# A change to a kernel

A Trainium2 kernel in raw Bass. Each change is traced through the code before it is run; then its result is given, and at the end why.

## The inputs

From the reference program:

~~~python
kernel_name = 'mk_prb_d2_jaxref_r8_5f08c1'
~~~

The reference program's inputs, by name, type and shape:

~~~text
L0_attn_x: float32 [1, 2048, 256]
L0_attn_Wqk: float32 [256, 256]
L0_attn_bqk: float32 [256]
L0_attn_Wv: float32 [256, 256]
L0_attn_bv: float32 [256]
L0_attn_Wu: float32 [256, 256]
L0_attn_bu: float32 [256]
L0_attn_Wo: float32 [256, 256]
L0_attn_bo: float32 [256]
L0_attn_ln_g: float32 [256]
L0_attn_ln_b: float32 [256]
L0_ffn_router_weight: float32 [8, 256]
L0_ffn_sh_gate: float32 [1024, 256]
L0_ffn_sh_up: float32 [1024, 256]
L0_ffn_sh_down: float32 [256, 1024]
L0_ffn_r_gate: float32 [128, 256]
L0_ffn_r_up: float32 [128, 256]
L0_ffn_r_down: float32 [256, 128]
L1_attn_W_q: float32 [256, 256]
L1_attn_W_dkv: float32 [64, 256]
L1_attn_W_uk: float32 [256, 64]
L1_attn_W_uv: float32 [256, 64]
L1_attn_W_o_w: float32 [256, 256]
L1_attn_W_o_b: float32 [256]
L1_ffn_gate_w: float32 [704, 256]
L1_ffn_up_w: float32 [704, 256]
L1_ffn_down_w: float32 [256, 704]
L1_ffn_gate_s: float32 [704]
L1_ffn_up_s: float32 [704]
L1_ffn_down_s: float32 [256]
~~~

## The kernel

This version passes the check below. Parts that the changes do not touch are left out, as marked.

~~~python
from contextlib import ExitStack
import concourse.bass as bass
from concourse import mybir
F32 = mybir.dt.float32
F32R = mybir.dt.float32r
BF16 = mybir.dt.bfloat16
ALU = mybir.AluOpType
ACT = mybir.ActivationFunctionType
AX_X = mybir.AxisListType.X
P = 128
T = 2048
D = 256
HEADS = 16
DH = D // HEADS
BLK = 512
NB = T // BLK
TPB = BLK // P
KD = D // P
INTER = 1024
MS = INTER // P
M0 = MS + 1
NR = 8
LAT = 64
M1 = 6
EPS = 1e-5
PAIRS = HEADS // 2
STACK = 3 * DH
QK_SCALE = 1.0 / DH ** 0.5
HI, LO = 0, 1
PASSES = ((HI, HI), (HI, LO), (LO, HI))
NEG = -1e30
RIGHT = "right"
LEADS, LAG = (8, 10, 12, 16), 3
STAGED = 16 * 6
NSTK = 4
RAW1 = KD * 512 + KD * 264 + KD * D + 2 * KD * M0 * P + M0 * D
RAW2 = KD * D + KD * 2 * LAT + 2 * D + 2 * KD * M1 * P + M1 * D + KD * D
def tally(plan, signals):
    count, table = {}, {}
    for step in plan:
        for name, n in signals[step[0]]:
            count[name] = count.get(name, 0) + n
            table[name, step] = count[name]
    return table
def stage1_plan():
    plan = [("ln", 0), ("w", 0), ("w", 1), ("T", 0, 0), ("T", 0, 1), ("wp", 2), ("proj", 0), ("w", 3), ("proj", 1),
            ("proj", 2), ("w", 4), ("proj", 3), ("w", 5), ("xb", 0)]
    for b in range(NB):
        for i in range(TPB):
            if b and i:
                plan.append(("proj", TPB * b + i))
            plan += [("ffn", b, 2 * i), ("ffn", b, 2 * i + 1)]
            if i == 1 and b + 1 < NB:
                plan += [("ln", b + 1), ("xb", b + 1)]
        if b + 1 < NB:
            plan += [("T", b + 1, 0), ("ffn", b, MS), ("comb", b), ("kv", b), ("T", b + 1, 1)]
            plan += [("proj", TPB * (b + 1))]
            plan += [("down", TPB * b + i) for i in range(TPB)]
    b = NB - 1
    plan.remove(("ffn", b, 2 * TPB - 1))
    plan += [("kv", b), ("qT", 0, 0), ("ffn", b, 2 * TPB - 1), ("kvx",), ("qT", 0, 1), ("ffn", b, MS), ("comb", b)]
    plan += [("out", 0, 0), ("out", 0, 1)] + [("down", TPB * b + i) for i in range(3)]
    plan += [("oT", 0, 0), ("down", T // P - 1), ("oT", 0, 1), ("wo", 0, 0), ("wo", 0, 1), ("ln2", 0), ("into2",)]
    return plan
SIGNALS1 = {
    "into2": [("ones_set", 2), ("vv_set", 2)], "into3": [("slot_zero", 5)], "spare": [("slot_zero", 5)],
    "w": [("w_hi", 1), ("w_lo", 1)],
    "wp": [("w_hi", 1), ("wp_lo", 1)],
    "ln": [("stats", TPB), ("aggr", TPB), ("vareps", 1), ("rstd", 1), ("ln_done", TPB)],
    "xb": [("xb_done", 1)],
    "T": [("T_done", 1), ("T_hi", 1), ("T_lo", 1)],
    "proj": [("proj_done", 1), ("z_done", 2), ("top_done", 1), ("zrelu", 1), ("act_z", 2), ("q_done", 1), ("zt", 1), ("quv", 2)],
    "ffn": [("gu_done", 1), ("tanh_done", 1), ("w_done", 1), ("h_raw", 1), ("h_hi", 1), ("h_lo", 1)],
    "kv": [("kv_done", 1)],
    "comb": [("gap", 1), ("egap", 1), ("comb_step", 3)],
    "down": [("down_done", 1), ("routed", 1), ("res_done", 1)],
}
def stage2_plan():
    def chain(b):
        return {"qT": [("qT", b, 0)], "qT'": [("qT", b, 1)], "out": [("out", b, 0)], "out'": [("out", b, 1)],
                "oT": [("oT", b, 0)], "oT'": [("oT", b, 1)], "wo": [("wo", b, 0)],
                "wo'": [("wo", b, 1), ("ln2", b), ("xb2", b)], "xT": [("xT", b, 0)], "xT'": [("xT", b, 1)]}
    plan = [("xb2", 0), ("xT", 0, 0), ("w2", 0), ("xT", 0, 1), ("w2", 1), ("w2", 2), ("w2", 3), ("w2s",), ("w2p", 5), ("w2", 4)]
    for b in range(NB):
        nxt = chain(b + 1) if b + 1 < NB else dict.fromkeys(chain(0), [])
        plan += [("q", b, 0)] + nxt["qT"]
        if b == 0:
            plan += [("w2d",), ("w2", 6), ("w2p", 7)]
        plan += [("f1", b, 0), ("q", b, 1), ("st", b, 0)] + nxt["qT'"]
        plan += [("f1", b, 1), ("c", b)] + nxt["out"] + nxt["out'"]
        plan += [("f1", b, 2), ("v", b, 0), ("f1", b, 3), ("k", b, 0)] + nxt["oT"] + [("f1", b, 4), ("k", b, 1)]
        plan += [("st", b, 1)] + nxt["oT'"] + [("f1", b, 5)] + nxt["wo"] + nxt["wo'"] + [("v", b, 1)]
        if b == NB - 2:
            plan += [("spare",), ("ld", 0, 0), ("ld", 0, 1)]
        plan += [("d1", b, 0)]
        plan += nxt["xT"] + [("d1", b, 1)] + nxt["xT'"]
    return plan
SIGNALS2 = {
    "w2": [("w2_hi", 1), ("w2_lo", 1)],
    "w2p": [("w2_hi", 1), ("w2p_lo", 1)],
    "w2s": [("scaled", 2)],
    "w2d": [("down_scaled", 1)],
    "kvx": [("kv_raw", 1), ("kv_hi", 1), ("kv_lo", 1), ("ln_halved", 2)],
    "qT": [("T2_done", 1), ("T2_hi", 1), ("T2_lo", 1)],
    "oT": [("T2_done", 1), ("T2_hi", 1), ("T2_lo", 1)],
    "xT": [("T2_done", 1), ("T2_hi", 1), ("T2_lo", 1)],
    "out": [("nat_done", 1), ("o_stats", 2), ("o_aggr", 2), ("o_eps", 1), ("o_rstd", 1), ("o_centred", 1),
            ("o_norm", 2), ("o_gate", 1), ("nat_free", 1)],
    "wo": [("nat_done", 1), ("nat_free", 1)],
    "ln2": [("stats2", TPB), ("aggr2", TPB), ("vareps2", 1), ("rstd2", 1), ("ln2_done", TPB)],
    "xb2": [("xb2_done", 1)],
    "q": [("col_done", 1), ("col_hi", 1), ("col_lo", 1)],
# ... lines 113 to 119 left out
def stage3_plan():
    steps = [(j, p) for j in range(NB) for p in range(PAIRS)]
    maxima, ends, begins, turn = [], [], [], []
    for n, s in enumerate(steps):
        begins.append(len(maxima))
        if n < NSTK:
            maxima.append(("ld", *s))
        for n, unit in enumerate((i, c, e) for i in range(TPB) for c in range(s[0] + 1) for e in range(2)):
            maxima.append(("mx", *s, *unit))
            if n == 3:
                maxima += turn
        turn = [("mt", *s)]
        maxima.append(("mr", *s))
        ends.append(len(maxima) + 6)
    maxima += turn
    plan, done, products, extras = [], 0, [], []
    for n, s in enumerate(steps):
        count = TPB * (s[0] + 1)
        for kt in range(count):
            after = ends[n + 1] - ends[n] if n + 1 < len(steps) else 0
            goal = min(len(maxima), ends[n] + LEADS[s[0]] + kt * after // count)
            if n + NSTK < len(steps):
                goal = min(goal, begins[n + NSTK])
            goal = max(done, goal)
            half = max((done + goal) // 2, min(goal, ends[n]))
            plan += maxima[done:half]
            plan.append(("sxd" if kt >= TPB * s[0] else "sx", *s, kt))
            if kt == count - 1 and n + NSTK < len(steps):
                plan.append(("ld", *steps[n + NSTK]))
            plan += maxima[half:goal]
            done = goal
            products.append(("pv", *s, kt))
            if len(products) > LAG:
                step = products.pop(0)
                plan.append(step)
                if step[3] == TPB * (step[1] + 1) - 1:
                    plan.append(("cx", *step[1:3]))
                    extras.append(("ct", *step[1:3]))
                    if step[2] == PAIRS - 1:
                        extras += [(kind, step[1], i) for i in range(TPB) for kind in ("fa", "fb")]
                elif extras:
                    plan.append(extras.pop(0))
    plan += products + extras
    plan += [("cx", *steps[-1]), ("ct", *steps[-1]), ("fa", NB - 1, 0)]
    for i in range(TPB):
        plan += [("fa", NB - 1, i + 1)] * (i + 1 < TPB) + [("fz", NB - 1, i)]
    return plan
def whole_plan():
    plan2, plan3 = stage2_plan(), stage3_plan()
    loads = [s for s in plan3 if s[0] == "ld" and s[1] == 0 and s[2] < NSTK]
    first = [("sxd", 0, 0, kt) for kt in range(TPB)]
    plan3 = [s for s in plan3 if s not in loads + first]
    cut = plan3.index(("mx", 0, 2, 0, 0, 0))
    head, plan3 = plan3[:cut], plan3[cut:]
    b = NB - 1
    take = lambda n: [head.pop(0) for _ in range(min(n, len(head)))]
    HOOKS = [("q", b, 1), ("f1", b, 0), ("f1", b, 1), ("f1", b, 2), ("c", b), ("v", b, 0), ("f1", b, 3), ("k", b, 0),
             ("f1", b, 4), ("k", b, 1), ("f1", b, 5), ("v", b, 1)]
    plan = []
    for s in plan2:
        if s == ("d1", b, 1):
            plan.append(first[0])
        plan.append(s)
        if s in HOOKS:
            plan += take(2)
        if s == ("v", b, 1):
            plan += take(len(head))
    return stage1_plan() + plan + [("into3",)] + loads[2:] + first[1:] + plan3
SIGNALS3 = {
    "ld": [],
    "mx": [("mx_done", 1), ("mx_red", 1)],
    "mr": [("m_all", 1)],
    "mt": [("m_turned", 1), ("m_neg", 1)],
    "sx": [("s_done", 1), ("p_exp", 1)],
    "sxd": [("s_done", 1), ("p_exp", 1), ("p_masked", 1)],
    "pv": [("pv_done", 1)],
    "cx": [("cx_out", 1)],
    "ct": [("cx_turned", 1), ("cx_rden", 1), ("cx_norm", 2)],
    "fa": [("fin_turned", 1), ("fin_hi", 1), ("fin_lo", 1)],
    "fb": [("fin_done", 1), ("fin_sum", 1)],
    "fz": [("fin_done", 1), ("fin_sum", 1)],
}
def build(nc, A, out):
    plan3 = stage3_plan()
    plan = whole_plan()
    at = tally(plan, {**SIGNALS1, **SIGNALS2, **SIGNALS3})
    def before(step, kinds, n=1):
        where = plan.index(step) if step else len(plan)
        for s in reversed(plan[:where]):
            if s[0] in kinds:
                n -= 1
                if n == 0:
                    return s
        return None
    ctx = ExitStack()
    with ctx:
        def sb(name, shape, dt=F32, scope=ctx, side=None):
            return scope.enter_context(nc.sbuf_tensor(name, shape, dt, side=side))
# ... lines 218 to 243 left out
        bo0 = sb("bo0", [P, D], F32, s1)
        xT1 = sb("xT1", [P, 2, KD, BLK], F32R, s1)
        z = sb("z", [P, 2, 776], F32, s1)
        zr = sb("zr", [P, 2, D], F32, s1)
        ez = sb("ez", [P, 2, D], F32, s1)
        tz = sb("tz", [P, 2, 2 * D], F32, s1)
        vn = sb("vn", [P, 2, TPB, D], F32, s1)
        tg1 = sb("tg1", [P, 2, BLK], F32, s1)
        hr1 = sb("hr1", [P, 2, BLK], F32, s1)
        raw1 = sb("raw1", [P, RAW1], F32, raw_scope)
        raw_scope.close()
        hT1 = sb("hT1", [P, 2, M0, BLK], F32R, s1)
        top = sb("top", [P, T // P, 8], F32, s1)
        gate = sb("gate", [P, 4, T // P], F32, s1)
# ... lines 258 to 274 left out
        bo1 = sb("bo1", [P, D], F32, s2)
        xT2 = sb("xT2", [P, 2, KD, BLK], F32R, s2)
        cT = sb("cT", [P, 2, BLK], F32R, s2)
        tg2 = sb("tg2", [P, 2, BLK], F32, s2)
        hr2 = sb("hr2", [P, 2, BLK], F32, s2)
        raw2 = sb("raw2", [P, RAW2], F32, raw2_scope)
        raw2_scope.close()
        qks = sb("qks", [P, 2, 2, BLK], F32R, s2)
        hT2 = sb("hT2", [P, 2, M1, BLK], F32R, s2)
        s2.close()
        s12.close()
        early = ExitStack()
        ks01 = sb("ks01", [P, 2, T], F32R, early, RIGHT)
        qs02 = sb("qs02", [P, 3, 2, BLK], F32R, early, RIGHT)
        cmask = sb("cmask", [P, BLK], F32, early, RIGHT)
        junk = sb("junk", [P, 2, BLK], BF16, early, RIGHT)
        mT = sb("mT", [2 * TPB, 2, P], F32R, early, RIGHT)
        mxp = sb("mxp", [P, 2, 2 * TPB, NB], F32, early, RIGHT)
        mall = sb("mall", [P, 2, 2 * TPB], F32, early, RIGHT)
        pr = sb("pr", [P, 4, 2, BLK], F32, early, RIGHT)
        ks23 = sb("ks23", [P, 2, T], F32R, s23)
        qs3 = sb("qs3", [P, 2, BLK], F32R, s23)
        ks = [ks01[:, 0, :], ks01[:, 1, :], ks23[:, 0, :], ks23[:, 1, :]]
        qs = [qs02[:, 0], qs02[:, 1], qs02[:, 2], qs3[:]]
        cxT = sb("cxT", [P, 2, 2 * P], F32, s23)
        rden = sb("rden", [P, 2, 2, 4], F32, s23)
        cx = sb("cx", [P, 2, TPB, D], F32, s23)
        fT = sb("fT", [P, 2, 2, KD, P], F32R, s23)
        yo = sb("yo", [P, 2, D], F32, s23)
        s23.close()
        early.close()
        bank = [ctx.enter_context(nc.psum_tensor(f"bank{i}", [P, 512], F32)) for i in range(4)]
        pairA = ctx.enter_context(nc.psum_tensor("pairA", [P, 2, 512], F32))
        pairB = ctx.enter_context(nc.psum_tensor("pairB", [P, 2, 512], F32))
        gu = [pairA, pairB]
        scr_q = nc.dram_tensor("scr_q", [HEADS, STACK + 1, T], F32, kind="Internal").ap()
        scr_k = nc.dram_tensor("scr_k", [HEADS, STACK + 1, T], F32, kind="Internal").ap()
        names = {n for sig in (SIGNALS1, SIGNALS2, SIGNALS3) for v in sig.values() for n, _ in v}
        names |= {"x_first", "x_rest", "z_bias_in", "qv_in", "gate_up_in", "down_in", "const_in", "mhalf_set",
                  "small2_in", "large2_in", "vec2_in", "ones_set", "ones_stored", "vv_set", "cmask_in", "ident_in", "slot_zero"}
        names |= {f"staged{b}{which}" for b in range(NB) for which in range(2)}
        names |= {f"stack_in{i}" for i in range(NSTK)} | {f"{n}{i}" for n in ("m_row", "fin_stored") for i in range(2)}
        S = {n: ctx.enter_context(nc.semaphore(n)) for n in sorted(names)}
        def wait(eng, name, step):
            eng.wait_ge(S[name], at[name, step])
        def wait_stacks(eng, j, p):
            s = j * PAIRS + p
            eng.wait_ge(S[f"stack_in{s % NSTK}"], 64 * (s // NSTK + 1))
        def wait_row(eng, s):
            eng.wait_ge(S[f"m_row{s % 2}"], 32 * (s // 2 + 1))
        def last(kind):
            return before(None, (kind,))
        def stage1_over(eng):
            for name, kinds in (("down_done", "down"), ("kv_done", "kv"), ("res_done", "down"), ("h_hi", "ffn"),
                                ("h_lo", "ffn"), ("act_z", "proj"), ("quv", "proj"), ("q_done", "proj"), ("egap", "comb")):
                wait(eng, name, last(kinds))
        def stage2_over(eng):
            for name, kinds in (("nat_done", "d1"), ("nat_free", "d1"), ("col_lo", "k"), ("T2_hi", "xT"), ("T2_lo", "xT"),
                                ("h2_hi", "f1"), ("h2_lo", "f1"), ("o_gate", "out")):
                wait(eng, name, last(kinds))
            for which in range(2):
                eng.wait_ge(S[f"staged{NB - 1}{which}"], STAGED)
        def product(pe, out, lhsT, rhs, n, start=True, stop=True):
            steps = [(k, a, b) for k in range(n) for a, b in PASSES]
            for i, (k, a, b) in enumerate(steps):
                mm = pe.matmul(out, lhsT(a, k), rhs(b, k), start=start and i == 0, stop=stop and i == len(steps) - 1)
            return mm
        def tiles(i, w=P):
            return slice(i * w, (i + 1) * w)
        def landing(raw, shapes):
            at, views = 0, []
            for k, n in shapes:
                views.append(raw[:, at:at + k * n].rearrange("p (k n) -> p k n", k=k))
                at += k * n
            return views
        split1 = [wqv, wur, wg, wup, wdn, wo0]
        raw1v = landing(raw1, [(t.shape[2], t.shape[3]) for t in split1])
# ... lines 352 to 358 left out
        def halves2(i):
            if i in (2, 3):
                return raw2v[i][0:LAT, 0, :], split2[i][:, HI, :], split2[i][:, LO, :]
            return raw2v[i], split2[i][:, HI], split2[i][:, LO]
        bank_kv, bank_T, bank_n = bank[0], bank[1], bank[2:4]
# ... lines 364 to 367 left out
        turn_of = {"down": "down_done", "mx": "mx_done", "fz": "fin_done"}
        def nat_bank(step):
            return None if step[0] == "proj" else (at[turn_of.get(step[0], "nat_done"), step] - 1) % 2
        nat_users = {}
        holder = [None, None]
        for s in plan:
            if s[0] in nat_free:
                mine = (0, 1) if nat_bank(s) is None else (nat_bank(s),)
                nat_users[s] = [h for i, h in enumerate(holder) if i in mine and h]
                for i in mine:
                    holder[i] = s
        def wait_nat(pe, step):
            for user in nat_users[step]:
                wait(pe, nat_free[user[0]], user)
        def wait_shared(pe, step):
            prev = before(step, tuple(shared_free))
            if prev:
                wait(pe, shared_free[prev[0]], prev)
        block = ctx.enter_context(nc.Block())
        @block.sync
        def _(sp):
# ... lines 389 to 402 left out
            for i in range(8):
                to = raw2v[i][0:LAT, 0, :] if i in (2, 3) else raw2v[i]
                source = A[source2[i]] if i in (2, 3) else A[source2[i]].rearrange("(k p) n -> p k n", p=P)
                sp.dma_start(to, source).then_inc(S[arrived2[i][0]], 16)
            sp.dma_start(gs1[:], A["gate_s1"]).then_inc(S["vec2_in"], 16)
            sp.dma_start(us1[:], A["up_s1"]).then_inc(S["vec2_in"], 16)
            sp.dma_start(ds1[:], A["down_s1"].partition_broadcast(P)).then_inc(S["vec2_in"], 16)
            sp.dma_start(bo1[:], A["b_o1"].partition_broadcast(P)).then_inc(S["vec2_in"], 16)
            sp.wait_ge(S["ones_set"], 2)
            for c in range(T // P):
                sp.dma_start(scr_k[:, STACK, tiles(c)], ones_row[:, 1, :]).then_inc(S["ones_stored"], 16)
                sp.dma_start(scr_q[:, STACK, tiles(c)], ones_row[:, 0, :]).then_inc(S["ones_stored"], 16)
            out_v = out.rearrange("(n p) d -> p n d", p=P)
            for step in plan:
                if step[0] == "st":
                    _, b, which = step
                    wait(sp, "col_lo", (("q", "k")[which], b, 1))
                    scratch, parts = ((scr_q, (HI, HI, LO)), (scr_k, (HI, LO, HI)))[which]
                    for hf in range(2):
                        for r, part in enumerate(parts):
                            sp.dma_start(scratch[hf * 8:(hf + 1) * 8, tiles(r, DH), tiles(b, BLK)],
                                         qks[:, part, hf, :].bitcast(F32)).then_inc(S[f"staged{b}{which}"], 16)
                elif step[0] == "ld":
                    _, j, p = step
                    s = j * PAIRS + p
                    if p == 0:
                        for which in range(2):
                            sp.wait_ge(S[f"staged{j}{which}"], STAGED)
                    if s == 0:
                        sp.wait_ge(S["ones_stored"], 2 * 16 * (T // P))
                        wait(sp, "o_gate", last("out"))
                        sp.dma_start(cmask[:], A["causal"]).then_inc(S["cmask_in"], 16)
                    if s < NSTK:
                        sp.wait_ge(S["slot_zero"], (2, 4, 6, 10)[s])
                    else:
                        jj, pp = divmod(s - NSTK, PAIRS)
                        wait(sp, "s_done", ("sxd", jj, pp, TPB * (jj + 1) - 1))
                    for e in range(2):
                        sp.dma_start(ks[s % NSTK][64 * e:64 * e + STACK + 1, 0:(j + 1) * BLK].bitcast(F32),
                                     scr_k[2 * p + e, :, 0:(j + 1) * BLK]).then_inc(S[f"stack_in{s % NSTK}"], 16)
                        sp.dma_start(qs[s % NSTK][64 * e:64 * e + STACK + 1, e, :].bitcast(F32),
                                     scr_q[2 * p + e, :, tiles(j, BLK)]).then_inc(S[f"stack_in{s % NSTK}"], 16)
                elif step[0] == "mt":
                    _, j, p = step
                    s = j * PAIRS + p
                    wait(sp, "m_neg", step)
                    for e in range(2):
                        sp.dma_start(qs[s % NSTK][64 * e + STACK:64 * e + STACK + 1, e, :].bitcast(F32),
                                     mT[TPB * e:TPB * (e + 1), s % 2, :].bitcast(F32)).then_inc(S[f"m_row{s % 2}"], 16)
                elif step[0] in ("fb", "fz"):
                    _, j, i = step
                    wait(sp, "fin_sum", step)
                    sp.dma_start(out_v[:, TPB * j + i, :], yo[:, i % 2, :]).then_inc(S[f"fin_stored{i % 2}"], 16)
            for parity in range(2):
                sp.wait_ge(S[f"fin_stored{parity}"], 16 * (T // P // 2))
        @block.tensor
        def _(pe):
            def turn(psum, src, i):
                return pe.transpose(psum, src, ident[:])
            pe.wait_ge(S["ident_in"], 16)
            scores = 0
            for step in plan:
                kind = step[0]
                if kind == "into2":
                    stage1_over(pe)
                elif kind == "into3":
                    stage2_over(pe)
                    wait(pe, "w2p_lo", ("w2p", 7))
                elif kind == "T":
# ... lines 472 to 474 left out
                    for i in range(TPB):
                        mm = turn(bank_T[:, tiles(i)], xn1[:, i, tiles(k)], i)
                    mm.then_inc(S["T_done"], 1)
                elif kind == "proj":
                    n = step[1]
# ... lines 480 to 484 left out
                    lhs = lambda a, k: xT1[:, a, k, tiles(i)]
                    product(pe, bank_n[0][:], lhs, lambda a, k: wqv[:, a, k, :], KD)
                    product(pe, bank_n[1][:, 0:264], lhs, lambda a, k: wur[:, a, k, :], KD).then_inc(S["proj_done"], 1)
                elif kind == "ffn":
                    _, b, m = step
# ... lines 490 to 495 left out
                    rhs = lambda a, k: xT1[:, a, k, :]
                    product(pe, gu[f % 2][:, 0, :], lambda a, k: wg[:, a, k, tiles(m)], rhs, KD)
                    product(pe, gu[f % 2][:, 1, :], lambda a, k: wup[:, a, k, tiles(m)], rhs, KD).then_inc(S["gu_done"], 1)
                elif kind == "kv":
                    b = step[1]
                    for i in range(TPB):
# ... lines 502 to 504 left out
                        for hf in range(2):
                            mm = pe.matmul(bank_kv[:, tiles(hf)], qn[:, n, tiles(hf)], vn[:, b % 2, i, tiles(hf)],
                                           start=(n == 0 and hf == 0), stop=(n == T // P - 1), skip_group_check=True)
                    mm.then_inc(S["kv_done"], 1)
                elif kind == "down":
                    n = step[1]
# ... lines 511 to 519 left out
                elif kind in ("qT", "oT", "xT"):
# ... lines 521 to 526 left out
                    for i in range(TPB):
                        src = qn[:, TPB * b + i, tiles(k)] if kind == "qT" else on[:, i, tiles(k)]
                        mm = turn(bank_T[:, tiles(i)], src, i)
                    mm.then_inc(S["T2_done"], 1)
                elif kind in ("out", "wo", "v", "d1"):
                    _, b, pair = step
# ... lines 533 to 546 left out
                    for t in range(2):
                        i = 2 * pair + t
                        lhs = lambda a, k: qT2[:, a, k, tiles(i)]
                        if kind == "out":
                            for hf in range(2):
                                mm = product(pe, o[:, t * D + hf * P:t * D + hf * P + P],
                                             lambda a, k: qT2[:, a, hf, tiles(i)], lambda a, k: kvb[:, a, hf, :], 1)
                        elif kind == "wo":
                            mm = product(pe, o[:, tiles(t, D)], lhs, lambda a, k: wo0[:, a, k, :], KD)
                        elif kind == "v":
                            mm = product(pe, o[:, tiles(t, D)], lambda a, k: cT[0:LAT, a, tiles(i)],
                                         lambda a, k: wv1[:, a, :], 1)
                        else:
                            mm = product(pe, o[:, tiles(t, D)], lambda a, m: hT2[:, a, m, tiles(i)],
                                         lambda a, m: wd1[:, a, m, :], M1)
                    mm.then_inc(S["nat_done"], 1)
                elif kind in ("q", "c", "k"):
                    b = step[1]
                    prev = before(step, ("q", "c", "k"))
                    if prev:
                        wait(pe, "col_lo", prev)
                    else:
                        wait(pe, "kv_raw", ("kvx",))
                    rhs = lambda a, k: xT2[:, a, k, :]
                    if kind == "q":
                        wait(pe, "T2_lo", ("xT", b, 1))
                        wait(pe, "w2_lo", ("w2", 0))
                        mm = product(pe, bank[0][:], lambda a, k: wq1[:, a, k, tiles(step[2])], rhs, KD)
                    elif kind == "c":
                        wait(pe, "w2_lo", ("w2", 1))
                        mm = product(pe, bank[0][:], lambda a, k: wc1[:, a, k, :], rhs, KD)
                    else:
                        wait(pe, "col_lo", ("c", b))
                        wait(pe, "w2_lo", ("w2", 2))
                        mm = product(pe, bank[0][:], lambda a, k: wk1[:, a, tiles(step[2])],
                                     lambda a, k: cT[0:LAT, a, :], 1)
                    mm.then_inc(S["col_done"], 1)
                elif kind == "f1":
                    _, b, m = step
                    f = b * M1 + m
                    if f == 0:
                        wait(pe, "w2_lo", ("w2", 4))
                        wait(pe, "w2p_lo", ("w2p", 5))
                    if f >= 2:
                        wait(pe, "h2_raw", ("f1", *divmod(f - 2, M1)))
                    rhs = lambda a, k: xT2[:, a, k, :]
                    product(pe, gu[f % 2][:, 0, :], lambda a, k: wg1[:, a, k, tiles(m)], rhs, KD)
                    product(pe, gu[f % 2][:, 1, :], lambda a, k: wu1[:, a, k, tiles(m)], rhs, KD)\
                        .then_inc(S["gu2_done"], 1)
                elif kind == "mx":
                    _, j, p, i, c, e = step
                    slot = (j * PAIRS + p) % NSTK
                    wait_stacks(pe, j, p)
                    w = BLK if c < j else (i + 1) * P
                    wait_nat(pe, step)
                    pe.matmul(bank_n[nat_bank(step)][:, 0:w], qs[slot][:, e, tiles(i)], ks[slot][:, c * BLK:c * BLK + w],
                              start=True, stop=True).then_inc(S["mx_done"], 1)
                elif kind == "mt":
                    _, j, p = step
                    wait(pe, "m_all", ("mr", j, p))
                    wait_shared(pe, step)
                    pe.transpose(bank[1][0:2 * TPB, 0:P], mall[:, (j * PAIRS + p) % 2, :], ident[:])\
                        .then_inc(S["m_turned"], 1)
                elif kind in ("sx", "sxd"):
                    _, j, p, kt = step
                    slot = (j * PAIRS + p) % NSTK
                    off = max(0, kt - TPB * j) * P
                    wait_row(pe, j * PAIRS + p)
                    if scores >= 2:
                        pe.wait_ge(S["p_exp"], scores - 1)
                    else:
                        wait(pe, "h2_raw", last("f1"))
                    for e in range(2):
                        mm = pe.matmul(gu[scores % 2][:, e, off:], ks[slot][:, tiles(kt)], qs[slot][:, e, off:],
                                       start=True, stop=True)
                    mm.then_inc(S["s_done"], 1)
                    scores += 1
                elif kind == "pv":
                    _, j, p, kt = step
                    own = ("sxd" if kt >= TPB * j else "sx", j, p, kt)
                    g = at["s_done", own] - 1
                    off = max(0, kt - TPB * j) * P
                    wait(pe, "p_masked" if own[0] == "sxd" else "p_exp", own)
                    if kt == 0 and (j or p):
                        wait(pe, "cx_out", before(step, ("cx",)))
                    elif kt == 0:
                        wait(pe, "col_lo", last("k"))
                        wait(pe, "nat_free", last("v"))
                    todo = [(e, hf) for hf in range(2) for e in range(2) if off < (hf + 1) * 2 * P]
                    for e, hf in todo:
                        lo = max(off, hf * 2 * P)
                        c = 2 * e + hf
                        mm = pe.matmul(bank[0][32 * c:32 * c + 32, lo - hf * 2 * P:2 * P], vv[:, kt, 2 * p + e, :],
                                       pr[:, g % 4, e, lo:(hf + 1) * 2 * P], start=(kt == 0),
                                       stop=(kt == TPB * j + 2 * hf + 1))
                    mm.then_inc(S["pv_done"], 1)
                elif kind == "ct":
                    _, j, p = step
                    wait(pe, "cx_out", ("cx", j, p))
                    wait_shared(pe, step)
                    for t in range(2):
                        mm = pe.transpose(bank[1][:, tiles(t)], cxT[:, p % 2, tiles(t)], ident[:])
                    mm.then_inc(S["cx_turned"], 1)
                elif kind == "fa":
                    _, j, i = step
                    wait(pe, "cx_norm", ("ct", j, PAIRS - 1))
                    wait_shared(pe, step)
                    for k in range(KD):
                        mm = pe.transpose(bank[1][:, tiles(k)], cx[:, j % 2, i, tiles(k)], ident[:])
                    mm.then_inc(S["fin_turned"], 1)
                elif kind in ("fb", "fz"):
                    _, j, i = step
                    wait(pe, "fin_lo", ("fa", j, i))
                    if kind == "fb":
                        wait_shared(pe, step)
                    else:
                        wait_nat(pe, step)
                    o = bank[1] if kind == "fb" else bank_n[nat_bank(step)]
                    product(pe, o[:, 0:D], lambda a, k: fT[:, i % 2, a, k, :], lambda a, k: wo1[:, a, k, :], KD)\
                        .then_inc(S["fin_done"], 1)
        @block.scalar
        def _(act):
            for step in plan:
                kind = step[0]
                if kind == "into2":
                    stage1_over(act)
                elif kind == "into3":
                    stage2_over(act)
                elif kind in ("w", "wp"):
# ... lines 676 to 692 left out
                elif kind == "ffn":
# ... lines 694 to 696 left out
                    if f >= 2:
                        wait(act, "h_raw", ("ffn", *divmod(f - 2, M0)))
                    act.activation(tg1[:, f % 2, :], gu[f % 2][:, 0, :], ACT.Tanh, scale=0.5).then_inc(S["tanh_done"], 1)
                    wait(act, "h_raw", step)
                    if f == 0:
# ... lines 702 to 777 left out
                elif kind == "cx":
# ... lines 779 to 781 left out
                    if s >= 2:
                        wait(act, "cx_turned", ("ct", *divmod(s - 2, PAIRS)))
                    act.activation(cxT[:, p % 2, :], bank[0][:, 0:2 * P], ACT.Copy).then_inc(S["cx_out"], 1)
                elif kind == "fa":
# ... lines 786 to 793 left out
        def _(dve):
# ... lines 795 to 826 left out
            def low(out, raw, hi, sem, scale=1.0):
                if scale == 1.0:
                    dve.tensor_tensor(out, raw, hi, ALU.subtract).then_inc(S[sem], 1)
                else:
                    dve.scalar_tensor_tensor(out, raw, scale, hi, ALU.mult, ALU.subtract).then_inc(S[sem], 1)
            for step in plan:
# ... lines 833 to 856 left out
                elif kind == "proj":
# ... lines 858 to 861 left out
                    if n >= 2:
                        wait(dve, "quv", ("proj", n - 2))
                        wait(dve, "q_done", ("proj", n - 2))
                    dve.tensor_tensor(z[:, n % 2, 0:512], bank_n[0][:], bias_z[:, 0:512], ALU.add).then_inc(S["z_done"], 1)
                    dve.tensor_tensor(z[:, n % 2, 512:776], bank_n[1][:, 0:264], bias_z[:, 512:776], ALU.add)\
                        .then_inc(S["z_done"], 1)
# ... lines 868 to 942 left out
                elif kind == "out":
# ... lines 944 to 947 left out
                    if prev:
                        wait(dve, "nat_free", prev)
                    wait(dve, *(("T2_done", ("xT", b - 1, 1)) if b else ("T_done", last("T"))))
                    wait(dve, "ln_halved", ("kvx",))
                    normalise_gain(lambda t: o[:, tiles(t, D)], lambda t: on[:, 2 * pair + t, :], lng[:], lnb[:], 2,
                                   ("o_stats", "o_aggr", "o_eps", "o_rstd", ["o_centred", "nat_free"], "o_norm"),
                                   {n: at[n, step] for n in ("o_stats", "o_aggr", "o_rstd", "o_centred", "nat_free")})
                elif kind == "wo" or kind == "d1":
# ... lines 956 to 958 left out
                    wait(dve, "nat_done", step)
                    wait(dve, *(("xb2_done", ("xb2", b)) if kind == "d1" else ("res_done", ("down", TPB * b + TPB - 1))))
                    dve.tensor_tensor(x[:, n:n + 2, :], o[:].rearrange("p (t d) -> p t d", t=2), x[:, n:n + 2, :], ALU.add)\
                        .then_inc(S["nat_free"], 1)
# ... lines 963 to 978 left out
                elif kind == "v":
# ... lines 980 to 982 left out
                    wait(dve, "nat_done", step)
                    dve.wait_ge(S["vv_set"], 2)
                    dve.tensor_copy(vv[:, n:n + 2, :, 0:DH], o[:].rearrange("p (t h d) -> p t h d", t=2, h=HEADS))\
                        .then_inc(S["nat_free"], 1)
# ... lines 987 to 997 left out
                elif kind == "mx":
# ... lines 999 to 1006 left out
                    if c < j:
                        dve.tensor_reduce(to, scores[:], AX_X, ALU.max).then_inc(S["mx_red"], 1)
                    else:
                        w = (i + 1) * P
                        if units >= 2:
                            dve.wait_ge(S["mx_red"], units - 1)
                        dve.tensor_tensor_reduce(junk[:, units % 2, 0:w], scores[:, 0:w], cmask[:, BLK - w:], 1.0, 0.0,
                                                 ALU.add, ALU.max, to).then_inc(S["mx_red"], 1)
                elif kind == "mr":
                    _, j, p = step
                    s = j * PAIRS + p
                    wait(dve, "mx_red", ("mx", j, p, TPB - 1, j, 1))
                    if s >= 2:
                        wait(dve, "m_turned", ("mt", *divmod(s - 2, PAIRS)))
                    dve.tensor_reduce(mall[:, s % 2, :], mxp[:, s % 2, :, 0:j + 1], AX_X, ALU.max).then_inc(S["m_all"], 1)
                elif kind == "ct":
# ... lines 1023 to 1042 left out
                elif kind in ("fb", "fz"):
# ... lines 1044 to 1046 left out
                    if n >= 2:
                        dve.wait_ge(S[f"fin_stored{i % 2}"], 16 * (n // 2))
                    o = bank[1] if kind == "fb" else bank_n[nat_bank(step)]
                    dve.tensor_tensor(yo[:, i % 2, :], o[:, 0:D], x[:, n, :], ALU.add).then_inc(S["fin_sum"], 1)
        @block.gpsimd
        def _(pool):
            pool.memset(mhalf[:], -0.5).then_inc(S["mhalf_set"], 1)
            pool.wait_ge(S["mhalf_set"], 1)
            def power(which, count, sem_in, value, sem_out):
                pool.wait_ge(S[sem_in], value)
                pool.tensor_tensor(rstd[:, which, 0:count], veps[:, which, 0:count], mhalf[:, 0:count], ALU.pow)\
                    .then_inc(S[sem_out], 1)
            for step in plan:
                kind = step[0]
                if kind == "into2":
                    stage1_over(pool)
                    pool.memset(ones_row[:, 0], 0.0).then_inc(S["ones_set"], 1)
                    pool.memset(ones_row[:, 1], 1.0).then_inc(S["ones_set"], 1)
                    pool.memset(vv[:, :, :, DH + 1:], 0.0).then_inc(S["vv_set"], 1)
                    pool.memset(vv[:, :, :, DH], 1.0).then_inc(S["vv_set"], 1)
                elif kind == "spare":
                    wait(pool, "T2_done", ("qT", NB - 1, 1))
                    wait(pool, "o_gate", last("out"))
                    for slot in range(2):
                        pool.memset(ks[slot].bitcast(F32), 0.0).then_inc(S["slot_zero"], 1)
                        pool.memset(qs[slot].bitcast(F32), 0.0).then_inc(S["slot_zero"], 1)
                    pool.memset(qs[2].bitcast(F32), 0.0).then_inc(S["slot_zero"], 1)
                elif kind == "into3":
                    stage2_over(pool)
                    for columns in (slice(0, BLK), slice(BLK, T)):
                        for slot in range(2, NSTK):
                            pool.memset(ks[slot][:, columns].bitcast(F32), 0.0).then_inc(S["slot_zero"], 1)
                    pool.memset(qs[3].bitcast(F32), 0.0).then_inc(S["slot_zero"], 1)
                elif kind == "ln":
                    if step[1]:
                        wait(pool, "ln_done", ("ln", step[1] - 1))
                    power(0, TPB, "vareps", at["vareps", step], "rstd")
                elif kind == "xb":
                    b = step[1]
                    wait(pool, "ln_done", ("ln", b))
                    pool.wait_ge(S["x_rest"], 32)
                    sl = tiles(b, TPB)
                    pool.tensor_tensor(x[:, sl, :], x[:, sl, :], bo0[:].unsqueeze(1).broadcast_to([P, TPB, D]), ALU.add)\
                        .then_inc(S["xb_done"], 1)
                elif kind == "wp":
                    i = step[1]
                    wait(pool, "w_hi", step)
                    pool.tensor_tensor(split1[i][:, LO], raw1v[i], split1[i][:, HI], ALU.subtract)\
                        .then_inc(S["wp_lo"], 1)
                elif kind == "proj":
                    n = step[1]
                    b, i = divmod(n, TPB)
# ... lines 1099 to 1118 left out
                elif kind == "out":
# ... lines 1120 to 1126 left out
                    wait(pool, "o_norm", step)
                    sl = slice(2 * pair, 2 * pair + 2)
                    n = TPB * b + 2 * pair
                    pool.tensor_tensor(on[:, sl, :], on[:, sl, :], un[:, n:n + 2, :], ALU.mult).then_inc(S["o_gate"], 1)
# ... lines 1131 to 1156 left out
def kernel(**inputs):
# ... lines 1158 to 1161 left out
    def padded(w, axis):
        pad = [(0, 0)] * w.ndim
        pad[axis] = (0, M1 * P - w.shape[axis])
        return np.pad(w, pad)
# ... lines 1166 to 1198 left out
    for name, value in laid.items():
        value = np.ascontiguousarray(value)
        arrays[f"in_{name}"] = value
        aps[name] = nc.dram_tensor(f"in_{name}", value.shape, mybir.dt.from_np(value.dtype), kind="ExternalInput").ap()
    out = nc.dram_tensor("out_y", (T, D), F32, kind="ExternalOutput").ap()
# ... lines 1204 to 1207 left out
~~~

## The check

Each version is built for the chip and then run in the instruction-level simulator with its race detector on. The run must end, and the outputs must be finite and agree with the reference within bounds. A version can fail by a data race, a semaphore race, a deadlock, NaN or inf, wrong values, a read of memory that it has not written, or a refusal by the build. The simulator fills memory that was never written with NaN and refuses most reads of bytes that still belong to an earlier tile. The race detector takes semaphore waits and drains, with what follows from them, as order. Queue order serves between TensorE's matmuls and transposes, except in the row-tile case below; on another engine it does not order a compute instruction's write after an earlier compute instruction's read, whatever the distance. It also counts as data races, when nothing orders them, two engines on one PSUM bank and 32-partition quadrant, reads included; two matmuls from different row tiles of one tiling mode into one bank and quadrant; and two Pool instructions in which different Q7 cores both read or both write the same 16 partitions, the cores being counted from each operand's start partition. A wait on an engine's compute instruction covers its earlier compute instructions. Most reads of SBUF or PSUM bytes last written under another tensor's name are refused, padding included.

## Change 1, to the kernel above

~~~diff
--- before.py
+++ after.py
@@ -31,6 +31,7 @@
 NEG = -1e30
 RIGHT = "right"
 LEADS, LAG = (8, 10, 12, 16), 3
+EARLY = 3
 STAGED = 16 * 6
 NSTK = 4
 RAW1 = KD * 512 + KD * 264 + KD * D + 2 * KD * M0 * P + M0 * D
@@ -63,7 +64,7 @@
     plan += [("oT", 0, 0), ("down", T // P - 1), ("oT", 0, 1), ("wo", 0, 0), ("wo", 0, 1), ("ln2", 0), ("into2",)]
     return plan
 SIGNALS1 = {
-    "into2": [("ones_set", 2), ("vv_set", 2)], "into3": [("slot_zero", 5)], "spare": [("slot_zero", 5)],
+    "into2": [("ones_set", 2), ("vv_set", 2)], "into3": [("slot_zero", 3)], "spare": [("slot_zero", 5)],
     "w": [("w_hi", 1), ("w_lo", 1)],
     "wp": [("w_hi", 1), ("wp_lo", 1)],
     "ln": [("stats", TPB), ("aggr", TPB), ("vareps", 1), ("rstd", 1), ("ln_done", TPB)],
@@ -91,7 +92,7 @@
         plan += [("f1", b, 2), ("v", b, 0), ("f1", b, 3), ("k", b, 0)] + nxt["oT"] + [("f1", b, 4), ("k", b, 1)]
         plan += [("st", b, 1)] + nxt["oT'"] + [("f1", b, 5)] + nxt["wo"] + nxt["wo'"] + [("v", b, 1)]
         if b == NB - 2:
-            plan += [("spare",), ("ld", 0, 0), ("ld", 0, 1)]
+            plan += [("spare",)] + [("ld", 0, p) for p in range(EARLY)]
         plan += [("d1", b, 0)]
         plan += nxt["xT"] + [("d1", b, 1)] + nxt["xT'"]
     return plan
@@ -169,7 +170,7 @@
     loads = [s for s in plan3 if s[0] == "ld" and s[1] == 0 and s[2] < NSTK]
     first = [("sxd", 0, 0, kt) for kt in range(TPB)]
     plan3 = [s for s in plan3 if s not in loads + first]
-    cut = plan3.index(("mx", 0, 2, 0, 0, 0))
+    cut = plan3.index(("mx", 0, EARLY, 0, 0, 0))
     head, plan3 = plan3[:cut], plan3[cut:]
     b = NB - 1
     take = lambda n: [head.pop(0) for _ in range(min(n, len(head)))]
@@ -184,7 +185,7 @@
             plan += take(2)
         if s == ("v", b, 1):
             plan += take(len(head))
-    return stage1_plan() + plan + [("into3",)] + loads[2:] + first[1:] + plan3
+    return stage1_plan() + plan + [("into3",)] + loads[EARLY:] + first[1:] + plan3
 SIGNALS3 = {
     "ld": [],
     "mx": [("mx_done", 1), ("mx_red", 1)],
@@ -294,7 +295,9 @@
         pr = sb("pr", [P, 4, 2, BLK], F32, early, RIGHT)
         ks23 = sb("ks23", [P, 2, T], F32R, s23)
         qs3 = sb("qs3", [P, 2, BLK], F32R, s23)
-        ks = [ks01[:, 0, :], ks01[:, 1, :], ks23[:, 0, :], ks23[:, 1, :]]
+        ks = [ks23[:, 0, :], ks23[:, 1, :], ks01[:, 0, :], ks01[:, 1, :]]
+        def k_stack(j, p):
+            return ks[p % NSTK] if j else ks01[:, p % 2, tiles(p // 2, BLK)]
         qs = [qs02[:, 0], qs02[:, 1], qs02[:, 2], qs3[:]]
         cxT = sb("cxT", [P, 2, 2 * P], F32, s23)
         rden = sb("rden", [P, 2, 2, 4], F32, s23)
@@ -433,12 +436,14 @@
                         wait(sp, "o_gate", last("out"))
                         sp.dma_start(cmask[:], A["causal"]).then_inc(S["cmask_in"], 16)
                     if s < NSTK:
-                        sp.wait_ge(S["slot_zero"], (2, 4, 6, 10)[s])
+                        sp.wait_ge(S["slot_zero"], (2, 4, 5, 6)[s])
                     else:
                         jj, pp = divmod(s - NSTK, PAIRS)
                         wait(sp, "s_done", ("sxd", jj, pp, TPB * (jj + 1) - 1))
+                    if s == PAIRS:
+                        sp.wait_ge(S["slot_zero"], 8)
                     for e in range(2):
-                        sp.dma_start(ks[s % NSTK][64 * e:64 * e + STACK + 1, 0:(j + 1) * BLK].bitcast(F32),
+                        sp.dma_start(k_stack(j, p)[64 * e:64 * e + STACK + 1, 0:(j + 1) * BLK].bitcast(F32),
                                      scr_k[2 * p + e, :, 0:(j + 1) * BLK]).then_inc(S[f"stack_in{s % NSTK}"], 16)
                         sp.dma_start(qs[s % NSTK][64 * e:64 * e + STACK + 1, e, :].bitcast(F32),
                                      scr_q[2 * p + e, :, tiles(j, BLK)]).then_inc(S[f"stack_in{s % NSTK}"], 16)
@@ -599,7 +604,7 @@
                     wait_stacks(pe, j, p)
                     w = BLK if c < j else (i + 1) * P
                     wait_nat(pe, step)
-                    pe.matmul(bank_n[nat_bank(step)][:, 0:w], qs[slot][:, e, tiles(i)], ks[slot][:, c * BLK:c * BLK + w],
+                    pe.matmul(bank_n[nat_bank(step)][:, 0:w], qs[slot][:, e, tiles(i)], k_stack(j, p)[:, c * BLK:c * BLK + w],
                               start=True, stop=True).then_inc(S["mx_done"], 1)
                 elif kind == "mt":
                     _, j, p = step
@@ -617,7 +622,7 @@
                     else:
                         wait(pe, "h2_raw", last("f1"))
                     for e in range(2):
-                        mm = pe.matmul(gu[scores % 2][:, e, off:], ks[slot][:, tiles(kt)], qs[slot][:, e, off:],
+                        mm = pe.matmul(gu[scores % 2][:, e, off:], k_stack(j, p)[:, tiles(kt)], qs[slot][:, e, off:],
                                        start=True, stop=True)
                     mm.then_inc(S["s_done"], 1)
                     scores += 1
@@ -1068,15 +1073,14 @@
                     wait(pool, "T2_done", ("qT", NB - 1, 1))
                     wait(pool, "o_gate", last("out"))
                     for slot in range(2):
-                        pool.memset(ks[slot].bitcast(F32), 0.0).then_inc(S["slot_zero"], 1)
+                        pool.memset(ks01[:, slot].bitcast(F32), 0.0).then_inc(S["slot_zero"], 1)
                         pool.memset(qs[slot].bitcast(F32), 0.0).then_inc(S["slot_zero"], 1)
                     pool.memset(qs[2].bitcast(F32), 0.0).then_inc(S["slot_zero"], 1)
                 elif kind == "into3":
                     stage2_over(pool)
-                    for columns in (slice(0, BLK), slice(BLK, T)):
-                        for slot in range(2, NSTK):
-                            pool.memset(ks[slot][:, columns].bitcast(F32), 0.0).then_inc(S["slot_zero"], 1)
                     pool.memset(qs[3].bitcast(F32), 0.0).then_inc(S["slot_zero"], 1)
+                    for slot in range(2):
+                        pool.memset(ks23[:, slot].bitcast(F32), 0.0).then_inc(S["slot_zero"], 1)
                 elif kind == "ln":
                     if step[1]:
                         wait(pool, "ln_done", ("ln", step[1] - 1))
~~~

### Trace

1. The hunks, in order.
- `EARLY = 3` is a new constant.
- `SIGNALS1["into3"]` drops `slot_zero` from 5 to 3 increments.
- `stage2_plan` emits `("ld", 0, p)` for p = 0, 1, 2 after `("spare",)`.
- `whole_plan` cuts plan3 at `("mx", 0, 3, 0, 0, 0)` instead of `("mx", 0, 2, 0, 0, 0)`, and appends `loads[3:]`.
- `ks` is permuted (0, 1 in ks23; 2, 3 in ks01). `k_stack` gives block 0 one 512-column piece of ks01 per pair.
- Sync: thresholds become (2, 4, 5, 6), a wait for 8 is added at s = 8, and the K destination becomes `k_stack`.
- Tensor: `mx` and `sx`/`sxd` read `k_stack`.
- Pool: `spare` clears ks01 and qs 0 to 2; `into3` clears qs3, then the two ks23 halves.

2. `slot_zero` counts. `spare` gives ks01[0]=1, qs0=2, ks01[1]=3, qs1=4, qs2=5, agreeing with `("slot_zero", 5)`. `into3` gives qs3=6, ks23[0]=7, ks23[1]=8, agreeing with 3. Load s=0 needs ks01[0] and qs0, so 2. Load s=1 needs 4. Load s=2 needs ks01[0] columns 512:1024 and qs2, so 5. Load s=3 needs qs3, so 6. Every threshold covers its buffers.

3. Do the block-0 pieces overlap? For p = 0..7 the pairs (p % 2, p // 2) run (0,0), (1,0), (0,1), (1,1), ..., (1,3). These are eight separate pieces inside 2 x 2048 columns. `(j + 1) * BLK` is 512 for j = 0, so slice `0:512` fits the piece, and `c` is 0 there. The shapes hold.

4. Does block 1 overwrite a piece still in use? Load s=8 writes ks23[0] after `slot_zero` 8. Load s=10 writes ks01[0] columns 0:1024, the pieces of p = 0 and p = 2, after `wait(sp, "s_done", ("sxd", 0, 6, 3))`. By the check's rule that wait covers earlier tensor instructions, so both pieces' readers have finished if plan order is as intended. Load s=11 waits on p = 7 and overwrites pieces p = 1 and 3. Padding rows 49..63 and 113..127 stay zero from the memsets. This closes.

5. What does the moved cut put in `head`? `stage3_plan` must be run by hand. In `maxima`, p=0 occupies indices 0..9 (ld, eight mx, mr), so `ends[0] = 16`. p=1 is 10..20: ld at 10, mx 11..14, mt of p=0 at 15, mx 16..19, mr 20; `ends[1] = 27`. p=2 is 21..31: ld 21, mx 22..25, mt 26, mx 27..30, mr 31; `ends[2] = 38`. p=3 begins at 32 with its ld; its first mx is index 33. `begins[4] = 43`.

6. First trips of the plan loop, n=0, count 4, after 11, `LEADS[0] = 8`:
- kt=0: goal 24, half 16. Indices 0..15, `sxd(0,0,0)`, indices 16..23.
- kt=1: goal 26, half 25. Index 24, `sxd(0,0,1)`, index 25.
- kt=2: goal 29, half 27. Index 26, `sxd(0,0,2)`, indices 27, 28.
- kt=3: goal 32, half 30. Index 29, `sxd(0,0,3)`, then `ld(0,4)`, then indices 30, 31. `products` now has 4 entries, above `LAG` = 3, so `pv(0,0,0)` is appended.

Then n=1, kt=0: goal 35, half 33. Index 32 (the ld of p=3), `sxd(0,1,0)`, then index 33, which is `mx(0,3,0,0,0)`.

7. `whole_plan` strips only `loads` (p below 4) and `first` (the four `sxd(0,0,kt)`). The old cut, index 22, came right after `sxd(0,0,0)`, so the old `head` held only mx, mt and mr. The new `head` also ends with `ld(0,4)`, mx, `mr(0,2)`, `pv(0,0,0)`, `sxd(0,1,0)`. It has 32 entries; `ld(0,4)` is the 28th and `pv(0,0,0)` the 31st.

8. Where does `head` land? Each hook takes two, and at `("v", b, 1)` `take(len(head))` empties it. Eleven hooks precede that one, giving 22 entries; the other ten, including `pv(0,0,0)` and `sxd(0,1,0)`, come right after `("v", 3, 1)`. The line `if s == ("d1", b, 1): plan.append(first[0])` places `sxd(0,0,0)` later, after `("d1", 3, 0)`. So `pv(0,0,0)` precedes `sxd(0,0,0)` in the plan.

9. Can that `pv` still go through? The tensor engine walks the plan and executes `wait(pe, "p_masked" if own[0] == "sxd" else "p_exp", own)` with own = `("sxd", 0, 0, 0)`. `tally` counts in plan order: `sxd(0,1,0)` is first, `sxd(0,0,0)` second, so the wait is for `p_masked` >= 2. No other kind signals `p_masked`. Its increments depend on score products by the tensor engine, and both `sxd(0,1,0)` and `sxd(0,0,0)` are issued after this `pv` in the same stream. The semaphore is 0 when the wait is reached and nothing earlier can raise it. The architecture page of the Trainium skill says each engine has its own instruction stream and synchronises only through semaphores, so a wait in the tensor stream is not overtaken by its later score matmuls. The stream stops for ever.

10. Does the queue reach that point? Earlier entries need loads 0 to 2, which come after `spare` with `slot_zero` 5, staged block 0 and `o_gate` of the last `out`, all earlier in the plan. `st(3,1)` precedes `v(3,1)`, so `ld(0,4)` does not hold the last stores back. The sync engine does stop at `ld(0,4)`, since `s_done` for `sxd(0,0,3)` lies behind `into3`, but that alone is not a cycle: the row load for pair 0 is already issued. The cycle is the one in step 9.

11. Other possible failures first? Allocations keep their sizes, so space is unchanged. All `at` keys exist, so the Python walk completes. The zeroing and the overwrites close in steps 2 to 4. The wait in step 9 is certain on every schedule, and nothing printed fails before it. The forecast is a deadlock on the tensor engine at `pv(0,0,0)`, waiting for a masked score tile that the same stream issues only later.

Verdict before the run: it deadlocks (chance of passing: 3 in 100).

### Result

The version deadlocked.

~~~text
DeadlockException: Deadlock detected!
simulate(): machine quiescent with 7 timeline(s) still parked — deadlock:
  Core 0: PE waits for PL, PL waits for ACT, ACT waits for PE.
  Core 0: PE is stuck at I-2999 (EventSemaphore, just before kernel.py:644): p_masked (Sem169) is 0 and must be >= 2. PL I-13298 (TensorScalarAffineSelect, kernel.py:1159) would add 1, but PL is stuck at it; 127 more instructions would add to it.
  Core 0: PL is stuck at I-13298 (TensorScalarAffineSelect, kernel.py:1159): p_exp (Sem168) is 0 and must be >= 1. ACT I-8736 (Activation, kernel.py:781) would add 1, but comes 1 instruction after I-8735, where ACT is stuck; 319 more instructions would add to it.
  Core 0: ACT is stuck at I-8735 (EventSemaphore, just before kernel.py:781): s_done (Sem179) is 0 and must be >= 1. PE I-3007 (Matmult, kernel.py:625) would add 1, but comes 7 instructions after I-2999, where PE is stuck; 319 more instructions would add to it.
  Core 0: SP is stuck at I-203 (DMACopy, kernel.py:446): s_done (Sem179) is 0 and must be >= 5. PE I-3007 (Matmult, kernel.py:625) would add 1, but comes 7 instructions after I-2999, where PE is stuck; 319 more instructions would add to it.
  Core 0: DVE is stuck at I-11119 (EventSemaphore, just before kernel.py:966): nat_done (Sem157) is 30 and must be >= 31. PE I-3046 (Matmult, kernel.py:343) would add 1, but comes 44 instructions after I-2999, where PE is stuck; 1 more instruction would add to it.
~~~

## Trying a fix

Steps 7 to 9 found it: PE's stuck `p_masked` >= 2 wait, with value 0, is the one before `pv(0,0,0)`; SP's `s_done` >= 5 belongs to `ld(0,4)`. `head` must carry only maxima steps, leaving strays after `first[1:]`.

~~~diff
--- before.py
+++ after.py
@@ -172,5 +172,6 @@
     plan3 = [s for s in plan3 if s not in loads + first]
     cut = plan3.index(("mx", 0, EARLY, 0, 0, 0))
-    head, plan3 = plan3[:cut], plan3[cut:]
+    head = [s for s in plan3[:cut] if s[0] in ("mx", "mr", "mt")]
+    plan3 = [s for s in plan3 if s not in head]
     b = NB - 1
     take = lambda n: [head.pop(0) for _ in range(min(n, len(head)))]
~~~

`head` keeps 29 maxima steps; `ld(0,4)`, `pv(0,0,0)` and `sxd(0,1,0)` now follow `first[1:]`, so all four score tiles of pair 0 precede them, in stream and in count. Pair 2's maxima still run early, with load 2 already cleared and issued. The remaining risk is a hidden hazard of the new early maxima or of the shared K pieces, since left-out vector lines guard `mxp` and the turns. Chance of passing: 88 in 100.

The patched version passed the check.

The run confirms that the strays in `head` were the only fault the check met; the patched version was not run on a chip. The patch cures the fault: `sxd(0,0,0)` is again first in the count and `pv(0,0,0)` follows it. The early third load and pair 2's early maxima stay, and no added wait buys the order. The run tested the new clears and `k_stack` only together.

## Why change 1 failed

The rule is that a wait in an engine's stream must not need an increment that hangs on later work of the same stream. Before the change the slice at pair 2 protected these lines: once `loads` and `first` were removed, only `mx`, `mr` and `mt` stood before it. A chip would likely hang too (not run): the Trainium skill's hang-debugging page lists unsatisfiable semaphore waits as a cause.

The trace in hindsight. Steps 6 to 9 decided it: running `stage3_plan` by hand showed what the new `head` held. Recounted, the 32 entries, `ld(0,4)` as 28th, `pv(0,0,0)` as 31st, the 22 entries at eleven hooks and the wait for 2 all hold, and the message prints that 2.

Step 7 is slightly false: the old cut "came right after `sxd(0,0,0)`"; indices 16 to 21 of `maxima` stand between. Its conclusion about the old `head` still holds.

The SP stop foreseen in step 10 is confirmed. The patched version's pass bears out, in the simulator, the zeroing and overwrite arguments of steps 2 to 4.

To carry over. When a constant moves the point at which a plan list is sliced and replayed earlier, list every kind of step that the slice now holds, and check that no wait needs, directly or through other engines, work that comes later in its own engine's stream.
